# Expert-routed GELU feed-forward, layer norm and gated low-rank safety response

A Trainium2 kernel in raw Bass, and a series of changes to it. Each change is traced through the code, then its result is given.

Two sequences of 1024 tokens are handled as four blocks of 512; the sync engine reads each sequence's expert index and loads that expert's weights. Per block the tensor engine transposes `x`, runs eight up units through three `up` banks and four down tiles through two `dn` banks, with float32 operands split into high and low `F32R` parts. The scalar engine applies GELU and makes most of the high parts; the vector engine makes most of the low parts and does the layer norm, helped by the pool's adds and powers. Between these, a 32-step orthonormalisation of `U` and `V` runs one step per slot: the pool's `gs_factor` makes a factor, and the vector engine's `gs_keys` and `gs_eliminate` form the next row. Named counting semaphores order all engines.

## The inputs

The reference program's inputs, by name, type and shape:

~~~text
x: float32 [2, 1024, 256]
itok_B_0_7: int32 [2]
condB_safetyscore: float32 [2]
L0_cond_Wi: float32 [8, 256, 1024]
L0_cond_bi: float32 [8, 1024]
L0_cond_Wo: float32 [8, 1024, 256]
L0_cond_bo: float32 [8, 256]
L0_cond_gamma: float32 [8, 256]
L0_cond_beta: float32 [8, 256]
L1_cond_U: float32 [256, 32]
L1_cond_V: float32 [256, 32]
L1_cond_safety_bias: float32 [256]
L1_cond_gate_w1: float32 [64, 256]
L1_cond_gate_b1: float32 [64]
L1_cond_gate_w2: float32 [1, 64]
L1_cond_gate_b2: float32 [1]
L1_cond_resp_w: float32 [256, 32]
L1_cond_resp_b: float32 [256]
~~~

## The kernel

This version passes the check below.

~~~python
from contextlib import ExitStack
import concourse.bass as bass
from concourse import mybir
P = 128
F32 = mybir.dt.float32
F32R = mybir.dt.float32r
I32 = mybir.dt.int32
ALU = mybir.AluOpType
ACT = mybir.ActivationFunctionType
AX_X = mybir.AxisListType.X
B, S, H = 2, 1024, 256
E, F = 8, 1024
R = 32
GH = 64
BT = 512
NB = B * S // BT
BPS = NB // B
TB = BT // P
TPS = S // P
NT = B * TPS
KH = H // P
NI = F // P
WC = 4
UPB = 3
LN_EPS = 1e-12
GS_EPS = 1e-8
def cond_seq_kernel(nc, x, itok, score, Wi, bi, Wo, bo, gamma, beta, U, V, safety_bias,
                    gate_w1, gate_b1, gate_w2, gate_b2, resp_w, resp_b, out):
    x_v = x.rearrange("b (n p) h -> p (b n) h", p=P)
    out_v = out.rearrange("b (n p) h -> p (b n) h", p=P)
    Wi_rows = Wi.rearrange("e h i -> (e h) i")
    Wo_rows = Wo.rearrange("e i h -> (e i) h")
    bi_rows = bi.rearrange("e (a p) -> (e a) p", p=P)
    with ExitStack() as ctx:
        def sb(name, shape, dt=F32):
            return ctx.enter_context(nc.sbuf_tensor(name, shape, dt))
        def bank(name):
            return ctx.enter_context(nc.psum_tensor(name, [P, 512], F32))
        def sem(name):
            return ctx.enter_context(nc.semaphore(name))
        xr = sb("xr", [P, NT, H])
        xT_hi = sb("xT_hi", [P, 2, KH, BT], F32R)
        xT_lo = sb("xT_lo", [P, 2, KH, BT], F32R)
        wi_raw = sb("wi_raw", [P, KH, F])
        wo_raw = sb("wo_raw", [P, NI, H])
        wi_hi = sb("wi_hi", [P, B, KH, F], F32R)
        wi_lo = sb("wi_lo", [P, B, KH, F], F32R)
        wo_hi = sb("wo_hi", [P, B, NI, H], F32R)
        wo_lo = sb("wo_lo", [P, B, NI, H], F32R)
        hf = sb("hf", [P, UPB, BT])
        h_hi = sb("h_hi", [P, NI, BT], F32R)
        h_lo = sb("h_lo", [P, NI, BT], F32R)
        hsT = sb("hsT", [P, NB, KH, BT])
        hs_sum = sb("hs_sum", [P, NB, KH])
        rows3 = sb("rows3", [1, B, 3, H])
        bc3 = sb("bc3", [P, B, 3, H])
        bi_sb = sb("bi_sb", [B * NI, P])
        biT = sb("biT", [P, B * NI])
        bn6 = sb("bn6", [P, NT, 6])
        mv = sb("mv", [P, NT, 2])
        ve = sb("ve", [P, NT])
        rstd = sb("rstd", [P, NT])
        idx = sb("idx", [1, B], I32)
        ident = sb("ident", [P, P])
        below = sb("below", [P, P])
        half_neg = sb("half_neg", [P, 1])
        half_pos = sb("half_pos", [P, 1])
        neg_two = sb("neg_two", [P, 1])
        UV = sb("UV", [P, 2, KH, R])
        rw = sb("rw", [P, KH, R])
        UT = sb("UT", [R, H])
        rwT = sb("rwT", [R, H])
        mask = sb("mask", [2 * R, R])
        eye2 = sb("eye2", [2 * R, R])
        gram = sb("gram", [2 * R, R])
        gs = sb("gs", [2 * R, 2 * R])
        gs_row = sb("gs_row", [2 * R, 2, 2 * R])
        gs_old = sb("gs_old", [2 * R, 2 * R])
        gs_k = sb("gs_k", [2 * R, R])
        gs_n = sb("gs_n", [2 * R, R])
        gs_ne = sb("gs_ne", [2 * R, R])
        gs_f = sb("gs_f", [2 * R, R])
        gs_c = sb("gs_c", [2 * R, R])
        gs_d = sb("gs_d", [2 * R, R])
        gs_dn = sb("gs_dn", [2 * R, 1])
        gs_rn = sb("gs_rn", [2 * R, 1])
        Ln = sb("Ln", [2 * R, R])
        LnT = sb("LnT", [2 * R, R])
        gw_sb = sb("gw_sb", [2 * R, R])
        uo_top = sb("uo_top", [R, R])
        urep = sb("urep", [P, KH, 3, R])
        vtv = sb("vtv", [R, 3, R])
        ur = sb("ur", [R, H])
        g_hi = sb("g_hi", [P, H], F32R)
        resp_rhs = sb("resp_rhs", [P, H], F32R)
        bias_raw = sb("bias_raw", [P, H])
        row_w = sb("row_w", [P, 1])
        row_m = sb("row_m", [P, 1])
        row_t = sb("row_t", [P, 2])
        proj = sb("proj", [P, NB, BT], F32R)
        w1_sb = sb("w1_sb", [GH, H])
        w1T = sb("w1T", [P, KH, GH])
        b1c = sb("b1c", [GH, 1])
        w2c = sb("w2c", [GH, 1])
        w2rep = sb("w2rep", [GH, P])
        b2c = sb("b2c", [P, 1])
        b2h = sb("b2h", [P, 1])
        sc_sb = sb("sc_sb", [P, B])
        mod_t = sb("mod_t", [P, B])
        mod_s = sb("mod_s", [P, B])
        h1 = sb("h1", [GH, B])
        act_t = sb("act_t", [P, B])
        act_s = sb("act_s", [P, B])
        strength = sb("strength", [P, B])
        up = [bank(f"up{i}") for i in range(UPB)]
        dn = [bank(f"dn{i}") for i in range(2)]
        tp = [bank(f"tp{i}") for i in range(2)]
        misc = bank("misc")
        idx_in = sem("idx_in")
        x_in = [sem(f"x_in{i}") for i in range(NB)]
        wi_in = [sem(f"wi_in{i}") for i in range(WC + 1)]
        wo_in = [sem(f"wo_in{i}") for i in range(B)]
        bi_in = sem("bi_in")
        rows_in = [sem(f"rows_in{i}") for i in range(B)]
        uv_in = sem("uv_in")
        rw_in = sem("rw_in")
        gate_in = sem("gate_in")
        bias_in = sem("bias_in")
        out_done = sem("out_done")
        consts = sem("consts")
        gram_pe = sem("gram_pe")
        setup_pe = sem("setup_pe")
        setup_act = sem("setup_act")
        gate_act = sem("gate_act")
        gate_dve = sem("gate_dve")
        tx_done = sem("tx_done")
        tx_hi = sem("tx_hi")
        tx_lo = sem("tx_lo")
        th_done = sem("th_done")
        th_out = sem("th_out")
        wi0_hi = sem("wi0_hi")
        wi0_lo = sem("wi0_lo")
        wo0_hi = sem("wo0_hi")
        wo0_lo_d = sem("wo0_lo_d")
        wo0_lo_p = sem("wo0_lo_p")
        w1_hi = sem("w1_hi")
        wi1_lo = sem("wi1_lo")
        wo1_lo = sem("wo1_lo")
        up_done = sem("up_done")
        gelu_done = sem("gelu_done")
        hlo_done = sem("hlo_done")
        down_done = sem("down_done")
        r_done = sem("r_done")
        bc_done = sem("bc_done")
        xb_done = sem("xb_done")
        bn_done = sem("bn_done")
        mv_done = sem("mv_done")
        stat_done = sem("stat_done")
        rstd_done = sem("rstd_done")
        y_done = sem("y_done")
        hs_done = sem("hs_done")
        old_done = sem("old_done")
        key_done = sem("key_done")
        row_done = sem("row_done")
        f_done = sem("f_done")
        gsu_done = sem("gsu_done")
        alg_pe = sem("alg_pe")
        alg_dve = sem("alg_dve")
        rhs_dve = sem("rhs_dve")
        pj_done = sem("pj_done")
        pj_hi = sem("pj_hi")
        pj_lo = sem("pj_lo")
        z_done = sem("z_done")
        g_act = sem("g_act")
        str_done = sem("str_done")
        fin_pe = sem("fin_pe")
        fin_dve = sem("fin_dve")
        dve_seq = sem("dve_seq")
        pool_seq = sem("pool_seq")
        block = ctx.enter_context(nc.Block())
        GS0 = 4
        WCUT = F // WC
        KCUT = NI // WC
        WO_D = 2
        resp_banks = [up[2], dn[0], dn[1]]
        def gs_slot(blk, it):
            return GS0 + blk * (NI // 2 + TB) + it // 2
        def wi_cut(t, b, c):
            return t[:, b, :, c * WCUT:(c + 1) * WCUT]
        def wo_cut(t, b, c):
            return t[:, b, c * KCUT:(c + 1) * KCUT, :]
        @block.sync
        def _(sp):
            sp.dma_start(idx[:], itok.rearrange("(a n) -> a n", a=1)).then_inc(idx_in, 16)
            sp.dma_start(xr[:, 0:TB, :], x_v[:, 0:TB, :]).then_inc(x_in[0], 16)
            sp.dma_start(UV[:, 0, :, :], U.rearrange("(k p) r -> p k r", p=P)).then_inc(uv_in, 16)
            sp.wait_ge(idx_in, 16)
            e = [sp.value_load(idx[0:1, b:b + 1], min_val=0, max_val=E - 1) for b in range(B)]
            def wi_of(b):
                return Wi_rows[bass.ds(e[b] * H, H), :].rearrange("(k p) i -> p k i", p=P)
            def wo_of(b):
                return Wo_rows[bass.ds(e[b] * F, F), :].rearrange("(k p) h -> p k h", p=P)
            def rows_of(b):
                for j, src in enumerate((bo, gamma, beta)):
                    sp.dma_start(rows3[0:1, b, j, :], src[bass.ds(e[b], 1), :]).then_inc(rows_in[b], 16)
            for c in range(WC):
                cut = slice(c * WCUT, (c + 1) * WCUT)
                sp.dma_start(wi_raw[:, :, cut], wi_of(0)[:, :, cut]).then_inc(wi_in[c], 16)
                if c == 0:
                    for b in range(B):
                        sp.dma_start(bi_sb[b * NI:(b + 1) * NI, :],
                                     bi_rows[bass.ds(e[b] * NI, NI), :]).then_inc(bi_in, 16)
            rows_of(0)
            sp.dma_start(wo_raw[:], wo_of(0)).then_inc(wo_in[0], 16)
            sp.dma_start(xr[:, TB:2 * TB, :], x_v[:, TB:2 * TB, :]).then_inc(x_in[1], 16)
            sp.dma_start(w1_sb[:], gate_w1).then_inc(gate_in, 16)
            sp.dma_start(b1c[:], gate_b1.rearrange("(n a) -> n a", a=1)).then_inc(gate_in, 16)
            sp.dma_start(w2c[:], gate_w2.rearrange("a n -> n a")).then_inc(gate_in, 16)
            sp.dma_start(b2c[:], gate_b2.rearrange("(a n) -> a n", a=1).to_broadcast([P, 1])).then_inc(gate_in, 16)
            sp.dma_start(sc_sb[:], score.rearrange("(a n) -> a n", a=1).to_broadcast([P, B])).then_inc(gate_in, 16)
            sp.dma_start(rw[:], resp_w.rearrange("(k p) r -> p k r", p=P)).then_inc(rw_in, 16)
            rows_of(1)
            sp.wait_ge(consts, 3)
            for j, src in enumerate((resp_b, safety_bias, resp_b, safety_bias)):
                sp.dma_start(bias_raw[96 + j:97 + j, :],
                             src.rearrange("(a n) -> a n", a=1)).then_inc(bias_in, 16)
            sp.wait_ge(wi0_hi, WC)
            sp.wait_ge(wi0_lo, WC)
            sp.dma_start(wi_raw[:], wi_of(1)).then_inc(wi_in[WC], 16)
            for i in range(2, NB):
                sp.dma_start(xr[:, i * TB:(i + 1) * TB, :],
                             x_v[:, i * TB:(i + 1) * TB, :]).then_inc(x_in[i], 16)
            sp.wait_ge(wo0_hi, WC)
            sp.wait_ge(wo0_lo_d, WO_D)
            sp.wait_ge(wo0_lo_p, WC - WO_D)
            sp.dma_start(wo_raw[:], wo_of(1)).then_inc(wo_in[1], 16)
            n = 0
            for d in range(0, TPS, 2):
                sp.wait_ge(fin_dve, d + 2)
                sp.dma_start(out_v[:, d:d + 2, :], xr[:, d:d + 2, :]).then_inc(out_done, 16)
                n += 16
            for d in range(TPS, NT):
                sp.wait_ge(fin_dve, d + 1)
                sp.dma_start(out_v[:, d, :], xr[:, d, :]).then_inc(out_done, 16)
                n += 16
            sp.wait_ge(out_done, n)
        @block.gpsimd
        def _(pool):
            g = nc.gpsimd
            count = {}
            def finish(ins, done=pool_seq):
                count[done.name] = count.get(done.name, 0) + 1
                ins.then_inc(done, 1)
                pool.wait_ge(done, count[done.name])
            finish(g.memset(ident[:], 0.0))
            finish(g.affine_select(out=ident[:], in_=ident[:], compare_op=ALU.not_equal, fill=1.0, base=0,
                                   pattern=[[-1, P]], channel_multiplier=1), consts)
            finish(g.memset(below[:], 1.0))
            finish(g.affine_select(out=below[:], in_=below[:], compare_op=ALU.is_gt, fill=0.0, base=0,
                                   pattern=[[-1, P]], channel_multiplier=1), consts)
            finish(g.memset(half_pos[:], 0.5))
            finish(g.memset(half_neg[:], -0.5))
            finish(g.memset(neg_two[:], -2.0))
            finish(g.memset(bias_raw[:], 0.0), consts)
            def gs_factor(i):
                pool.wait_ge(row_done, i + 1)
                d = gs_row[:, i % 2, i:i + 1]
                finish(g.tensor_tensor(gs_n[:, i:i + 1], d, half_pos[0:2 * R, :], ALU.pow))
                finish(g.tensor_scalar(gs_ne[:, i:i + 1], gs_n[:, i:i + 1], GS_EPS, None, ALU.add))
                finish(g.tensor_tensor(gs_f[:, i:i + 1], gs_ne[:, i:i + 1], neg_two[0:2 * R, :],
                                       ALU.pow), f_done)
            def wo_lo_part(b, c, hi_done, n, done):
                pool.wait_ge(hi_done, n)
                finish(g.tensor_tensor(wo_cut(wo_lo, b, c), wo_raw[:, c * KCUT:(c + 1) * KCUT, :],
                                       wo_cut(wo_hi, b, c).bitcast(F32), ALU.subtract), done)
            def spread_rows(b):
                pool.wait_ge(rows_in[b], 48)
                finish(g.partition_broadcast(bc3[:, b, :, :].rearrange("p j h -> p (j h)"),
                                             rows3[0:1, b, :, :].rearrange("p j h -> p (j h)")), bc_done)
            def add_bo(d):
                if d % TB == 0:
                    pool.wait_ge(tx_done, KH * (d // TB + 1))
                finish(g.tensor_tensor(xr[:, d, :], xr[:, d, :], bc3[:, d // TPS, 0, :], ALU.add), xb_done)
            def inv_std(d):
                pool.wait_ge(stat_done, d + 1)
                finish(g.tensor_tensor(rstd[:, d:d + 1], ve[:, d:d + 1], half_neg[:], ALU.pow), rstd_done)
            for i in range(GS0):
                gs_factor(i)
            spread_rows(0)
            gs_factor(GS0)
            add_bo(0)
            for blk in range(NB):
                for it in range(NI):
                    if it % 2 == 0:
                        if gs_slot(blk, it) + 1 < R:
                            gs_factor(gs_slot(blk, it) + 1)
                        if blk == 0:
                            if it // 2 < WC - WO_D:
                                c = it // 2
                                wo_lo_part(0, c, wo0_hi, c + 1, wo0_lo_p)
                            elif it == 4:
                                add_bo(1)
                                add_bo(2)
                            else:
                                add_bo(3)
                    if it % 2 == 1 and blk >= 1:
                        if blk == BPS and it == 1:
                            spread_rows(1)
                        add_bo(blk * TB + it // 2)
                        if blk == BPS and it // 2 >= 2:
                            c = it // 2
                            wo_lo_part(1, c, w1_hi, WC + c + 1, wo1_lo)
                for t in range(TB):
                    if gs_slot(blk, NI + 2 * t) + 1 < R:
                        gs_factor(gs_slot(blk, NI + 2 * t) + 1)
                    inv_std(blk * TB + t)
                    if blk == BPS - 1 and t >= 2:
                        wo_lo_part(1, t - 2, w1_hi, WC + t - 1, wo1_lo)
        @block.scalar
        def _(act):
            act.wait_ge(consts, 1)
            nc.scalar.activation(act_t[:, 0:1], ident[:, 0:1], ACT.Gelu)
            act.dma_start(UV[:, 1, :, :], V.rearrange("(k p) r -> p k r", p=P)).then_inc(uv_in, 16)
            def tx_evac(blk):
                for k in range(KH):
                    act.wait_ge(tx_done, KH * blk + k + 1)
                    nc.scalar.activation(xT_hi[:, blk % 2, k, :], tp[k][:], ACT.Copy).then_inc(tx_hi, 1)
            def th_evac(blk):
                for k in range(KH):
                    act.wait_ge(th_done, KH * blk + k + 1)
                    nc.scalar.activation(hsT[:, blk, k, :], tp[k][:], ACT.Copy,
                                         accum_out=hs_sum[:, blk, k:k + 1]).then_inc(th_out, 1)
            def gelu(u):
                blk, it = divmod(u, NI)
                b = blk // BPS
                act.wait_ge(up_done, u + 1)
                if u >= UPB:
                    act.wait_ge(hlo_done, u - UPB + 1)
                bias = biT[:, b * NI + it:b * NI + it + 1]
                nc.scalar.activation(hf[:, u % UPB, :], up[u % UPB][:], ACT.Gelu, bias=bias)
                nc.scalar.activation(h_hi[:, it, :], up[u % UPB][:], ACT.Gelu, bias=bias)\
                  .then_inc(gelu_done, 1)
            def w1_part(n):
                m, c = divmod(n, WC)
                if m == 0:
                    act.wait_ge(wi_in[WC], 16)
                    o, raw = wi_cut(wi_hi, 1, c), wi_raw[:, :, c * WCUT:(c + 1) * WCUT]
                else:
                    act.wait_ge(wo_in[1], 16)
                    o, raw = wo_cut(wo_hi, 1, c), wo_raw[:, c * KCUT:(c + 1) * KCUT, :]
                nc.scalar.activation(o, raw, ACT.Copy).then_inc(w1_hi, 1)
            def proj_hi(blk):
                act.wait_ge(pj_done, blk + 1)
                nc.scalar.activation(proj[0:96, blk, :], up[blk % 2][0:96, :], ACT.Copy).then_inc(pj_hi, 1)
            def gate(b):
                act.wait_ge(z_done, 2 * b + 1)
                nc.scalar.activation(h1[:, b:b + 1], misc[0:GH, 0:1], ACT.Relu, bias=b1c[:],
                                     scale=1.0 / S).then_inc(g_act, 1)
                act.wait_ge(z_done, 2 * b + 2)
                nc.scalar.activation(act_t[:, b:b + 1], misc[:, 4:5], ACT.Tanh, bias=b2h[:],
                                     scale=0.5).then_inc(g_act, 1)
            tx_evac(0)
            for c in range(WC):
                act.wait_ge(wi_in[c], 16)
                nc.scalar.activation(wi_cut(wi_hi, 0, c), wi_raw[:, :, c * WCUT:(c + 1) * WCUT],
                                     ACT.Copy).then_inc(wi0_hi, 1)
            act.wait_ge(setup_pe, 1)
            nc.scalar.activation(biT[:], misc[:, 0:B * NI], ACT.Copy).then_inc(setup_act, 1)
            act.wait_ge(setup_act, 1)
            for blk in range(NB):
                for it in range(NI):
                    gelu(blk * NI + it)
                    if blk >= 1 and it == 5:
                        th_evac(blk - 1)
                if blk + 1 < NB:
                    tx_evac(blk + 1)
                if blk == 0:
                    act.wait_ge(gate_in, 80)
                    nc.scalar.activation(mod_t[:], sc_sb[:], ACT.Tanh, scale=0.5).then_inc(gate_act, 1)
                    act.wait_ge(setup_pe, 2)
                    nc.scalar.activation(w1T[:].rearrange("p k n -> p (k n)"), misc[:, 0:KH * GH],
                                         ACT.Copy).then_inc(setup_act, 1)
                    act.wait_ge(setup_pe, 3)
                    nc.scalar.activation(UT[:], misc[0:R, 0:H], ACT.Copy)
                    nc.scalar.activation(rwT[:], misc[0:R, H:2 * H], ACT.Copy).then_inc(setup_act, 1)
                if blk < BPS:
                    for c in range(WC):
                        w1_part(blk * WC + c)
                if blk == 2:
                    act.wait_ge(gate_dve, 1)
                    gate(0)
                if blk == 3:
                    for i in range(3):
                        proj_hi(i)
            th_evac(3)
            gate(1)
            proj_hi(3)
        @block.vector
        def _(dve):
            v = nc.vector
            seq = [0]
            def link(ins):
                seq[0] += 1
                ins.then_inc(dve_seq, 1)
                dve.wait_ge(dve_seq, seq[0])
            def tx_rest(blk):
                for k in range(KH):
                    dve.wait_ge(tx_hi, KH * blk + k + 1)
                    v.tensor_tensor(xT_lo[:, blk % 2, k, :], tp[k][:],
                                    xT_hi[:, blk % 2, k, :].bitcast(F32), ALU.subtract).then_inc(tx_lo, 1)
            def gs_old_row(i):
                if i >= 2:
                    dve.wait_ge(gsu_done, i - 1)
                v.stream_shuffle(gs_old[:, i:], gs[:, i:], [i] * R).then_inc(old_done, 1)
            def gs_keys(i):
                dve.wait_ge(f_done, i + 1)
                v.tensor_tensor(gs_k[:, i:i + 1], gs_row[:, i % 2, i + 1:i + 2], gs_f[:, i:i + 1],
                                ALU.mult).then_inc(key_done, 1)
                v.scalar_tensor_tensor(out=gs_c[:, i:i + 1], in0=gs[:, i:i + 1], scalar=gs_f[:, i:i + 1],
                                       in1=mask[:, i:i + 1], op0=ALU.mult, op1=ALU.mult)\
                 .then_inc(key_done, 1)
            def gs_eliminate(i):
                cols = slice(i + 1, R + i + 1)
                new = slice(i + 1, 2 * R)
                dve.wait_ge(key_done, 2 * i + 1)
                dve.wait_ge(old_done, i + 1)
                v.scalar_tensor_tensor(out=gs_row[:, (i + 1) % 2, new], in0=gs_row[:, i % 2, new],
                                       scalar=gs_k[:, i:i + 1], in1=gs_old[:, new],
                                       op0=ALU.mult, op1=ALU.subtract, reverse1=True).then_inc(row_done, 1)
                dve.wait_ge(key_done, 2 * i + 2)
                v.scalar_tensor_tensor(out=gs[:, cols], in0=gs_row[:, i % 2, cols],
                                       scalar=gs_c[:, i:i + 1], in1=gs[:, cols],
                                       op0=ALU.mult, op1=ALU.subtract, reverse1=True).then_inc(gsu_done, 1)
            def gs_step(i):
                if i + 1 < R:
                    gs_old_row(i + 1)
                    gs_keys(i)
                    gs_eliminate(i)
            def h_low(u):
                dve.wait_ge(gelu_done, u + 1)
                v.tensor_tensor(h_lo[:, u % NI, :], hf[:, u % UPB, :],
                                h_hi[:, u % NI, :].bitcast(F32), ALU.subtract).then_inc(hlo_done, 1)
            def ln_sum(d):
                dve.wait_ge(xb_done, d + 1)
                dve.wait_ge(down_done, d + 1)
                v.tensor_tensor(xr[:, d, :], dn[d % 2][:, 0:H], xr[:, d, :], ALU.add).then_inc(r_done, 1)
            def ln_partial(d):
                dve.wait_ge(r_done, d + 1)
                v.bn_stats(bn6[:, d, :], xr[:, d, :]).then_inc(bn_done, 1)
            def ln_moments(d):
                dve.wait_ge(bn_done, d + 1)
                v.bn_aggr(mv[:, d, :], bn6[:, d, :]).then_inc(mv_done, 1)
            def ln_guard(d):
                dve.wait_ge(mv_done, d + 1)
                v.tensor_scalar(ve[:, d:d + 1], mv[:, d, 1:2], LN_EPS, None, ALU.add).then_inc(stat_done, 1)
            def ln_gamma(d):
                dve.wait_ge(mv_done, d + 1)
                v.scalar_tensor_tensor(out=xr[:, d, :], in0=xr[:, d, :], scalar=mv[:, d, 0:1],
                                       in1=bc3[:, d // TPS, 1, :], op0=ALU.subtract, op1=ALU.mult)\
                 .then_inc(y_done, 1)
            def ln_beta(d):
                dve.wait_ge(y_done, d + 1)
                dve.wait_ge(rstd_done, d + 1)
                v.scalar_tensor_tensor(out=xr[:, d, :], in0=xr[:, d, :], scalar=rstd[:, d:d + 1],
                                       in1=bc3[:, d // TPS, 2, :], op0=ALU.mult, op1=ALU.add)\
                 .then_inc(hs_done, 1)
            def proj_rest(blk):
                dve.wait_ge(pj_hi, blk + 1)
                v.tensor_tensor(proj[64:96, blk, :], up[blk % 2][64:96, :],
                                proj[64:96, blk, :].bitcast(F32), ALU.subtract).then_inc(pj_lo, 1)
            def gate_strength(b):
                dve.wait_ge(g_act, 2 * b + 2)
                link(v.tensor_scalar(act_s[:, b:b + 1], act_t[:, b:b + 1], 0.5, 0.5, ALU.mult, ALU.add))
                v.tensor_tensor(strength[:, b:b + 1], act_s[:, b:b + 1], mod_s[:, b:b + 1], ALU.mult)\
                 .then_inc(str_done, 1)
                dve.wait_ge(str_done, b + 1)
            def final(d):
                dve.wait_ge(fin_pe, d + 1)
                v.scalar_tensor_tensor(out=xr[:, d, :], in0=resp_banks[d % 3][:, 0:H],
                                       scalar=strength[:, d // TPS:d // TPS + 1], in1=xr[:, d, :],
                                       op0=ALU.mult, op1=ALU.add).then_inc(fin_dve, 1)
            dve.wait_ge(consts, 2)
            for q in range(2):
                rows = slice(q * R, (q + 1) * R)
                v.tensor_copy(mask[rows, :], below[rows, rows])
                v.tensor_copy(eye2[rows, :], ident[rows, rows])
                v.tensor_copy(gs[rows, R:2 * R], ident[rows, rows])
            link(v.tensor_tensor(row_t[96:P, 0:1], ident[96:P, 96:97], ident[96:P, 97:98], ALU.add))
            link(v.tensor_tensor(row_m[96:P, :], ident[96:P, 98:99], ident[96:P, 99:100], ALU.add))
            link(v.tensor_tensor(row_w[96:P, :], row_t[96:P, 0:1], row_m[96:P, :], ALU.subtract))
            dve.wait_ge(gram_pe, 1)
            v.tensor_copy(gram[:], dn[0][0:2 * R, 0:R])
            link(v.tensor_copy(gs[:, 0:R], dn[0][0:2 * R, 0:R]))
            v.stream_shuffle(gs_row[:, 0, :], gs[:], [0] * R).then_inc(row_done, 1)
            for i in range(GS0):
                if i == 0:
                    dve.wait_ge(row_done, 1)
                gs_step(i)
                if i == 0:
                    tx_rest(0)
                dve.wait_ge(wi0_hi, i + 1)
                v.tensor_tensor(wi_cut(wi_lo, 0, i), wi_raw[:, :, i * WCUT:(i + 1) * WCUT],
                                wi_cut(wi_hi, 0, i).bitcast(F32), ALU.subtract).then_inc(wi0_lo, 1)
            for blk in range(NB):
                for it in range(NI):
                    u = blk * NI + it
                    if it % 2 == 0 and gs_slot(blk, it) < R:
                        gs_step(gs_slot(blk, it))
                    if blk == 0 and it < WC:
                        dve.wait_ge(wo_in[0], 16)
                        v.tensor_copy(wo_cut(wo_hi, 0, it), wo_raw[:, it * KCUT:(it + 1) * KCUT, :])\
                         .then_inc(wo0_hi, 1)
                    h_low(u)
                    if blk == 0 and WC - WO_D <= it < WC:
                        dve.wait_ge(wo0_hi, it + 1)
                        v.tensor_tensor(wo_cut(wo_lo, 0, it), wo_raw[:, it * KCUT:(it + 1) * KCUT, :],
                                        wo_cut(wo_hi, 0, it).bitcast(F32), ALU.subtract)\
                         .then_inc(wo0_lo_d, 1)
                    if blk >= 1 and it == 0:
                        ln_beta(blk * TB - 1)
                    if blk == 1 and it % 2 == 1:
                        c = it // 2
                        dve.wait_ge(w1_hi, c + 1)
                        v.tensor_tensor(wi_cut(wi_lo, 1, c), wi_raw[:, :, c * WCUT:(c + 1) * WCUT],
                                        wi_cut(wi_hi, 1, c).bitcast(F32), ALU.subtract).then_inc(wi1_lo, 1)
                if blk == 3:
                    dve.wait_ge(f_done, R)
                    dve.wait_ge(gsu_done, R - 1)
                    link(v.tensor_tensor(gs_d[:], gs_ne[:], eye2[:], ALU.mult))
                    link(v.reduce_sum(gs_dn[:], gs_d[:], axis=AX_X))
                    link(v.reciprocal(gs_rn[:], gs_dn[:]))
                    link(v.tensor_scalar(Ln[:], gs[:, R:2 * R], gs_rn[:], None, ALU.mult))
                    v.transpose(LnT[:], Ln[:]).then_inc(alg_dve, 1)
                if blk + 1 < NB:
                    tx_rest(blk + 1)
                if blk == 0:
                    dve.wait_ge(gate_act, 1)
                    v.tensor_scalar(b2h[:], b2c[:], 0.5, None, ALU.mult)
                    v.tensor_copy(w2rep[:], w2c[:].to_broadcast([GH, P]))
                    v.tensor_scalar(mod_s[:], mod_t[:], 0.5, 0.5, ALU.mult, ALU.add).then_inc(gate_dve, 1)
                for t in range(TB):
                    d = blk * TB + t
                    step = gs_slot(blk, NI + 2 * t)
                    if blk == 3 and t == 0:
                        dve.wait_ge(alg_pe, 1)
                        v.tensor_copy(gw_sb[R:2 * R, :], tp[0][R:2 * R, 0:R])
                        v.tensor_copy(uo_top[:], misc[0:R, 0:R]).then_inc(alg_dve, 1)
                        uo = misc[:, 0:KH * R].rearrange("p (k r) -> p k r", k=KH)
                        for k in range(KH):
                            last = v.tensor_copy(urep[:, k, :, :],
                                                 uo[:, k, :].unsqueeze(1).to_broadcast([P, 3, R]))
                        last.then_inc(alg_dve, 1)
                    if blk == 3 and t == 1:
                        dve.wait_ge(alg_pe, 2)
                        v.tensor_copy(vtv[:], tp[0][0:R, 0:R].unsqueeze(1).to_broadcast([R, 3, R]))
                        v.tensor_copy(ur[:], misc[0:R, 0:H]).then_inc(alg_dve, 1)
                    if blk == 3 and t == 2:
                        dve.wait_ge(alg_pe, 3)
                        link(v.tensor_copy(g_hi[0:96, :], misc[0:96, 0:H]))
                        v.tensor_copy(resp_rhs[0:R, :], g_hi[0:R, :].bitcast(F32))
                        v.tensor_copy(resp_rhs[2 * R:3 * R, :], g_hi[2 * R:3 * R, :].bitcast(F32))
                        v.tensor_tensor(resp_rhs[R:2 * R, :], misc[R:2 * R, 0:H],
                                        g_hi[R:2 * R, :].bitcast(F32), ALU.subtract).then_inc(rhs_dve, 1)
                    if blk == 3 and t == 3:
                        proj_rest(0)
                    ln_sum(d)
                    if step + 1 < R:
                        gs_old_row(step + 1)
                        gs_keys(step)
                    ln_partial(d)
                    if step + 1 < R:
                        gs_eliminate(step)
                    ln_moments(d)
                    if t >= 1:
                        ln_beta(d - 1)
                    ln_guard(d)
                    ln_gamma(d)
                    if blk == 1 and t == 0:
                        dve.wait_ge(bias_in, 64)
                        link(v.tensor_copy(g_hi[96:P, :], bias_raw[96:P, :]))
                        v.scalar_tensor_tensor(out=resp_rhs[96:P, :], in0=bias_raw[96:P, :],
                                               scalar=row_m[96:P, :], in1=g_hi[96:P, :].bitcast(F32),
                                               op0=ALU.mult, op1=ALU.subtract, reverse1=True)
                    if blk == 1 and t >= 1:
                        for i in ((0,), (1,), (2, 3))[t - 1]:
                            v.tensor_copy(proj[96:P, i, :], row_w[96:P, :].to_broadcast([R, BT]))
                if blk == 2:
                    gate_strength(0)
            ln_beta(NT - 1)
            for d in range(4):
                final(d)
                if d == 0:
                    proj_rest(1)
            proj_rest(2)
            final(4)
            final(5)
            gate_strength(1)
            for d in range(6, 10):
                final(d)
            proj_rest(3)
            for d in range(10, NT):
                final(d)
        @block.tensor
        def _(pe):
            def x_transposes(blk):
                pe.wait_ge(x_in[blk], 16)
                for k in range(KH):
                    if blk == 1:
                        pe.wait_ge(tx_lo, k + 1)
                    elif blk >= 2:
                        pe.wait_ge(th_out, KH * (blk - 2) + k + 1)
                    for t in range(TB):
                        last = nc.tensor.transpose(tp[k][:, t * P:(t + 1) * P],
                                                   xr[:, blk * TB + t, k * P:(k + 1) * P], ident[:])
                    last.then_inc(tx_done, 1)
            def hs_transposes(blk):
                pe.wait_ge(hs_done, (blk + 1) * TB)
                for k in range(KH):
                    if blk + 1 < NB:
                        pe.wait_ge(tx_lo, KH * (blk + 1) + k + 1)
                    else:
                        pe.wait_ge(alg_dve, 4)
                    for t in range(TB):
                        last = nc.tensor.transpose(tp[k][:, t * P:(t + 1) * P],
                                                   xr[:, blk * TB + t, k * P:(k + 1) * P], ident[:])
                    last.then_inc(th_done, 1)
            def up_unit(u):
                blk, it = divmod(u, NI)
                b, s = blk // BPS, blk % 2
                if u >= UPB:
                    pe.wait_ge(gelu_done, u - UPB + 1)
                if it == 0:
                    pe.wait_ge(tx_lo, KH * (blk + 1))
                if blk == 0:
                    pe.wait_ge(wi0_lo, it * WC // NI + 1)
                elif blk == BPS and it == 0:
                    pe.wait_ge(wi1_lo, WC)
                cut = slice(it * P, (it + 1) * P)
                parts = [(wi_hi, xT_hi), (wi_hi, xT_lo), (wi_lo, xT_hi)]
                for k in range(KH):
                    for n, (w, xs) in enumerate(parts):
                        last = nc.tensor.matmul(up[u % UPB][:], w[:, b, k, cut], xs[:, s, k, :],
                                                start=(k == 0 and n == 0),
                                                stop=(k == KH - 1 and n == len(parts) - 1))
                last.then_inc(up_done, 1)
            def down_tile(d):
                blk, t = divmod(d, TB)
                b = blk // BPS
                if d >= 2:
                    pe.wait_ge(r_done, d - 1)
                cut = slice(t * P, (t + 1) * P)
                parts = [(h_hi, wo_hi), (h_hi, wo_lo), (h_lo, wo_hi)]
                for k in range(NI):
                    c = k // KCUT
                    if t == 0:
                        pe.wait_ge(hlo_done, blk * NI + k + 1)
                        if blk == 0 and c < WC - WO_D:
                            pe.wait_ge(wo0_lo_p, c + 1)
                        elif blk == 0:
                            pe.wait_ge(wo0_lo_d, c - (WC - WO_D) + 1)
                        elif blk == BPS:
                            pe.wait_ge(wo1_lo, c + 1)
                    for n, (h, w) in enumerate(parts):
                        last = nc.tensor.matmul(dn[d % 2][:, 0:H], h[:, k, cut], w[:, b, k, :],
                                                start=(k == 0 and n == 0),
                                                stop=(k == NI - 1 and n == len(parts) - 1))
                    if blk == 3 and (t, k) == (0, 3):
                        pe.wait_ge(alg_dve, 1)
                        pe.wait_ge(setup_act, 3)
                        pe.wait_ge(th_out, KH * 3)
                        nc.tensor.matmul(tp[0][R:2 * R, 0:R], gram[R:2 * R, :], LnT[R:2 * R, :],
                                         start=True, stop=True)
                        for j in range(KH):
                            small = nc.tensor.matmul(misc[:, j * R:(j + 1) * R], UT[:, j * P:(j + 1) * P],
                                                     LnT[0:R, :], start=True, stop=True)
                        small.then_inc(alg_pe, 1)
                    if blk == 3 and (t, k) == (1, 3):
                        pe.wait_ge(alg_dve, 3)
                        nc.tensor.matmul(tp[0][0:R, 0:R], LnT[R:2 * R, :], gw_sb[R:2 * R, :],
                                         start=True, stop=True)
                        nc.tensor.matmul(misc[0:R, 0:H], uo_top[:], rwT[:], start=True, stop=True)\
                          .then_inc(alg_pe, 1)
                    if blk == 3 and (t, k) == (1, 7):
                        project(0)
                    if blk == 3 and (t, k) == (2, 3):
                        pe.wait_ge(alg_dve, 4)
                        nc.tensor.matmul(misc[0:96, 0:H], vtv[:].rearrange("p j r -> p (j r)"), ur[:],
                                         start=True, stop=True).then_inc(alg_pe, 1)
                    if blk == 3 and (t, k) == (3, 0):
                        project(1)
                last.then_inc(down_done, 1)
            def project(blk):
                if blk >= 2:
                    pe.wait_ge(pj_lo, blk - 1)
                pe.wait_ge(gelu_done, NB * NI)
                pe.wait_ge(th_out, KH * (blk + 1))
                for k in range(KH):
                    last = nc.tensor.matmul(up[blk % 2][0:96, :],
                                            urep[:, k, :, :].rearrange("p j r -> p (j r)"),
                                            hsT[:, blk, k, :], start=(k == 0), stop=(k == KH - 1))
                last.then_inc(pj_done, 1)
            def gate_hidden(b):
                pe.wait_ge(th_out, KH * (b * BPS + BPS))
                n = 0
                for s in range(BPS):
                    for k in range(KH):
                        last = nc.tensor.matmul(misc[0:GH, 0:1], w1T[:, k, :],
                                                hs_sum[:, b * BPS + s, k:k + 1], start=(n == 0),
                                                stop=(n == BPS * KH - 1))
                        n += 1
                last.then_inc(z_done, 1)
            def gate_out(b):
                pe.wait_ge(g_act, 2 * b + 1)
                nc.tensor.matmul(misc[:, 4:5], w2rep[:], h1[:, b:b + 1], start=True, stop=True)\
                  .then_inc(z_done, 1)
            def response(d):
                blk, t = divmod(d, TB)
                pe.wait_ge(pj_lo, blk + 1)
                if d == 0:
                    pe.wait_ge(rhs_dve, 1)
                if d in (1, 2):
                    pe.wait_ge(r_done, NT - 2 + d)
                if d >= 3:
                    pe.wait_ge(fin_dve, d - 2)
                nc.tensor.matmul(resp_banks[d % 3][:, 0:H], proj[:, blk, t * P:(t + 1) * P],
                                 resp_rhs[:], start=True, stop=True).then_inc(fin_pe, 1)
            pe.wait_ge(consts, 1)
            pe.wait_ge(uv_in, 32)
            for m in range(2):
                for k in range(KH):
                    last = nc.tensor.matmul(dn[0][m * R:(m + 1) * R, 0:R], UV[:, m, k, :], UV[:, m, k, :],
                                            start=(k == 0), stop=(k == KH - 1))
            last.then_inc(gram_pe, 1)
            x_transposes(0)
            pe.wait_ge(bi_in, 32)
            nc.tensor.transpose(misc[:, 0:B * NI], bi_sb[:], ident[0:B * NI, 0:B * NI])\
              .then_inc(setup_pe, 1)
            for blk in range(NB):
                for it in range(NI):
                    up_unit(blk * NI + it)
                    if blk >= 1 and it == 4:
                        hs_transposes(blk - 1)
                if blk + 1 < NB:
                    x_transposes(blk + 1)
                for t in range(TB):
                    if blk == 0 and t == 1:
                        pe.wait_ge(gate_in, 80)
                        pe.wait_ge(setup_act, 1)
                        for k in range(KH):
                            last = nc.tensor.transpose(misc[:, k * GH:(k + 1) * GH],
                                                       w1_sb[:, k * P:(k + 1) * P], ident[0:GH, 0:GH])
                        last.then_inc(setup_pe, 1)
                    if blk == 0 and t == 2:
                        pe.wait_ge(rw_in, 16)
                        pe.wait_ge(setup_act, 2)
                        for k in range(KH):
                            nc.tensor.transpose(misc[0:R, k * P:(k + 1) * P], UV[:, 0, k, :], ident[:])
                        for k in range(KH):
                            last = nc.tensor.transpose(misc[0:R, H + k * P:H + (k + 1) * P],
                                                       rw[:, k, :], ident[:])
                        last.then_inc(setup_pe, 1)
                    if blk == 2 and t == 1:
                        pe.wait_ge(gate_dve, 1)
                        gate_hidden(0)
                    if blk == 2 and t == 2:
                        gate_out(0)
                    down_tile(blk * TB + t)
            project(2)
            for d in range(3):
                response(d)
            hs_transposes(3)
            for d in range(3, 6):
                response(d)
            gate_hidden(1)
            gate_out(1)
            project(3)
            for d in range(6, NT):
                response(d)
_INS = ["x", "itok_B_0_7", "condB_safetyscore", "L0_cond_Wi", "L0_cond_bi", "L0_cond_Wo", "L0_cond_bo",
        "L0_cond_gamma", "L0_cond_beta", "L1_cond_U", "L1_cond_V", "L1_cond_safety_bias",
        "L1_cond_gate_w1", "L1_cond_gate_b1", "L1_cond_gate_w2", "L1_cond_gate_b2", "L1_cond_resp_w",
        "L1_cond_resp_b"]
def kernel(**inputs):
    import numpy as _np
    import concourse.bacc as _bacc
    from concourse import mybir as _mybir
    from concourse.bass_utils import run_bass_kernel_spmd as _run
    nc = _bacc.Bacc("TRN2", target_bir_lowering=False, num_devices=1)
    arrays, args = {}, []
    for name in _INS:
        a = _np.ascontiguousarray(inputs[name])
        arrays[f"in_{name}"] = a
        args.append(nc.dram_tensor(f"in_{name}", a.shape, _mybir.dt.from_np(a.dtype), kind="ExternalInput").ap())
    out = nc.dram_tensor("out_0", (B, S, H), _mybir.dt.float32, kind="ExternalOutput").ap()
    cond_seq_kernel(nc, *args, out)
    r = _run(nc, [arrays], core_ids=[0])
    return r.results[0]["out_0"]
~~~

## The check

Each version is built for the chip and then run in the instruction-level simulator with its race detector on. The run must end, and the outputs must be finite and agree with the reference within bounds. A version can fail by a data race (a PSUM bank conflict among them), a semaphore race, a deadlock, NaN or inf, wrong values, a read of memory that it has not written, or a refusal by the build. The simulator fills memory that was never written with NaN and refuses most reads of bytes that still belong to an earlier tile.

## Change 1, to the kernel above

~~~diff
--- before.py
+++ after.py
@@ -414,7 +414,7 @@
                 v.stream_shuffle(gs_old[:, i:], gs[:, i:], [i] * R).then_inc(old_done, 1)
             def gs_keys(i):
                 dve.wait_ge(f_done, i + 1)
-                v.tensor_tensor(gs_k[:, i:i + 1], gs_row[:, i % 2, i + 1:i + 2], gs_f[:, i:i + 1],
+                v.tensor_scalar(gs_k[:, i:i + 1], gs_row[:, i % 2, i + 1:i + 2], gs_f[:, i:i + 1], None,
                                 ALU.mult).then_inc(key_done, 1)
                 v.scalar_tensor_tensor(out=gs_c[:, i:i + 1], in0=gs[:, i:i + 1], scalar=gs_f[:, i:i + 1],
                                        in1=mask[:, i:i + 1], op0=ALU.mult, op1=ALU.mult)\
~~~

In `gs_keys`, the product written to `gs_k` is now issued as `tensor_scalar` with the `gs_f` column as a per-partition scalar, instead of `tensor_tensor`. Two things are to be checked: whether the new form computes the same `gs_row` by `gs_f` product in every partition, and whether the waits on `f_done` and `key_done` still order the write of `gs_f`, this instruction and the read of `gs_k`.

Before and after, the operands are `gs_row[:, i % 2, i + 1:i + 2]` and `gs_f[:, i:i + 1]`, float32 columns of 64 partitions that start at partition 0. With `None` as the second scalar and `ALU.mult`, `tensor_scalar` multiplies each partition's element by that partition's scalar; `Ln[:]` is already made that way from `gs_rn[:]`. The Trainium skill, page "DVE: scalar operands, raw-bit mode, write accounting and state across instructions", describes a pointer scalar as one value per partition. The 64 products are the same.

On the pool, the last instruction of `gs_factor(i)` writes column i of `gs_f` and carries the `f_done` increment. The indices run 0 to 31 in order, so a count of i + 1 means column i is written, and `dve.wait_ge(f_done, i + 1)` still precedes the product. Each step adds 2 to `key_done`: the product raises it from 2i to 2i + 1, and `dve.wait_ge(key_done, 2 * i + 1)` stands before `scalar=gs_k[:, i:i + 1]`. No column of `gs_f` or `gs_k` is written twice, so no later write to either needs ordering.

Verdict: it passes the check.

Result: the version passed the check.

## Change 2, on top of change 1

~~~diff
--- before.py
+++ after.py
@@ -286,17 +286,17 @@
                 finish(g.tensor_tensor(rstd[:, d:d + 1], ve[:, d:d + 1], half_neg[:], ALU.pow), rstd_done)
             for i in range(GS0):
                 gs_factor(i)
-            spread_rows(0)
-            gs_factor(GS0)
-            add_bo(0)
+                if i == GS0 - 2:
+                    spread_rows(0)
+                if i == GS0 - 1:
+                    add_bo(0)
             for blk in range(NB):
                 for it in range(NI):
-                    if it % 2 == 0:
-                        if gs_slot(blk, it) + 1 < R:
-                            gs_factor(gs_slot(blk, it) + 1)
+                    if it % 2 == 0 and gs_slot(blk, it) < R:
+                        gs_factor(gs_slot(blk, it))
                         if blk == 0:
                             if it // 2 < WC - WO_D:
-                                c = it // 2
+                                c = WO_D + it // 2
                                 wo_lo_part(0, c, wo0_hi, c + 1, wo0_lo_p)
                             elif it == 4:
                                 add_bo(1)
@@ -311,8 +311,8 @@
                             c = it // 2
                             wo_lo_part(1, c, w1_hi, WC + c + 1, wo1_lo)
                 for t in range(TB):
-                    if gs_slot(blk, NI + 2 * t) + 1 < R:
-                        gs_factor(gs_slot(blk, NI + 2 * t) + 1)
+                    if gs_slot(blk, NI + 2 * t) < R:
+                        gs_factor(gs_slot(blk, NI + 2 * t))
                     inv_std(blk * TB + t)
                     if blk == BPS - 1 and t >= 2:
                         wo_lo_part(1, t - 2, w1_hi, WC + t - 1, wo1_lo)
@@ -421,7 +421,7 @@
                  .then_inc(key_done, 1)
             def gs_eliminate(i):
                 cols = slice(i + 1, R + i + 1)
-                new = slice(i + 1, 2 * R)
+                new = slice(i + 1, R + i + 2)
                 dve.wait_ge(key_done, 2 * i + 1)
                 dve.wait_ge(old_done, i + 1)
                 v.scalar_tensor_tensor(out=gs_row[:, (i + 1) % 2, new], in0=gs_row[:, i % 2, new],
@@ -511,7 +511,7 @@
                         v.tensor_copy(wo_cut(wo_hi, 0, it), wo_raw[:, it * KCUT:(it + 1) * KCUT, :])\
                          .then_inc(wo0_hi, 1)
                     h_low(u)
-                    if blk == 0 and WC - WO_D <= it < WC:
+                    if blk == 0 and it < WO_D:
                         dve.wait_ge(wo0_hi, it + 1)
                         v.tensor_tensor(wo_cut(wo_lo, 0, it), wo_raw[:, it * KCUT:(it + 1) * KCUT, :],
                                         wo_cut(wo_hi, 0, it).bitcast(F32), ALU.subtract)\
@@ -654,10 +654,10 @@
                     c = k // KCUT
                     if t == 0:
                         pe.wait_ge(hlo_done, blk * NI + k + 1)
-                        if blk == 0 and c < WC - WO_D:
-                            pe.wait_ge(wo0_lo_p, c + 1)
+                        if blk == 0 and c < WO_D:
+                            pe.wait_ge(wo0_lo_d, c + 1)
                         elif blk == 0:
-                            pe.wait_ge(wo0_lo_d, c - (WC - WO_D) + 1)
+                            pe.wait_ge(wo0_lo_p, c - WO_D + 1)
                         elif blk == BPS:
                             pe.wait_ge(wo1_lo, c + 1)
                     for n, (h, w) in enumerate(parts):
~~~

The change moves the pool's `gs_factor` calls to the vector engine's step slots, swaps which `wo_lo` cuts each engine computes, and narrows `new` in `gs_eliminate`. Two things are to be checked: whether every `gs_row` column that a step reads was written by the step before, and whether the pool's `wo0_hi` waits and the vector engine's `f_done` waits can all be met in program order.

`v.stream_shuffle(gs_row[:, 0, :], gs[:], [0] * R)` fills all 64 columns of slot 0 of `gs_row`. With `R` 32, step 0 has `new` equal to columns 1 to 33: it reads them from slot 0 and writes them to slot 1. Step 1 has columns 2 to 34 and reads them from slot 1, whose only writer so far is step 0. Column 34 there was never written, so `gs_eliminate(1)` reads unwritten memory. On a chip the stray bytes would reach `gs` through step 2's `cols`, 3 to 34.

In block 0 at `it` 0 the pool runs `gs_factor(4)`, bringing `f_done` to 5, then `wo_lo_part` with `c` 2, which needs `wo0_hi` at 3. That third increment sits at the vector engine's `it` 2, behind `gs_keys(5)`, which needs `f_done` at 6. `gs_factor(5)` lies behind the pool's wait, so a deadlock also exists. It is met second: `gs_step(1)` runs in `for i in range(GS0):`, ahead of block 0 on the vector engine.

Verdict: it reads memory that it has not written, or goes out of bounds.

Result: the version read memory that it had not written, or went out of bounds.

~~~text
RuntimeError: Attempt to read data for sbuf tensor gs_row (id: 42) accessed memory that's partially uninitialized
~~~

## Change 3, on top of change 1

~~~diff
--- before.py
+++ after.py
@@ -286,14 +286,14 @@
                 finish(g.tensor_tensor(rstd[:, d:d + 1], ve[:, d:d + 1], half_neg[:], ALU.pow), rstd_done)
             for i in range(GS0):
                 gs_factor(i)
-            spread_rows(0)
-            gs_factor(GS0)
-            add_bo(0)
+                if i == GS0 - 2:
+                    spread_rows(0)
+                if i == GS0 - 1:
+                    add_bo(0)
             for blk in range(NB):
                 for it in range(NI):
-                    if it % 2 == 0:
-                        if gs_slot(blk, it) + 1 < R:
-                            gs_factor(gs_slot(blk, it) + 1)
+                    if it % 2 == 0 and gs_slot(blk, it) < R:
+                        gs_factor(gs_slot(blk, it))
                         if blk == 0:
                             if it // 2 < WC - WO_D:
                                 c = it // 2
@@ -311,8 +311,8 @@
                             c = it // 2
                             wo_lo_part(1, c, w1_hi, WC + c + 1, wo1_lo)
                 for t in range(TB):
-                    if gs_slot(blk, NI + 2 * t) + 1 < R:
-                        gs_factor(gs_slot(blk, NI + 2 * t) + 1)
+                    if gs_slot(blk, NI + 2 * t) < R:
+                        gs_factor(gs_slot(blk, NI + 2 * t))
                     inv_std(blk * TB + t)
                     if blk == BPS - 1 and t >= 2:
                         wo_lo_part(1, t - 2, w1_hi, WC + t - 1, wo1_lo)
@@ -511,7 +511,7 @@
                         v.tensor_copy(wo_cut(wo_hi, 0, it), wo_raw[:, it * KCUT:(it + 1) * KCUT, :])\
                          .then_inc(wo0_hi, 1)
                     h_low(u)
-                    if blk == 0 and WC - WO_D <= it < WC:
+                    if blk == 0 and it < WO_D:
                         dve.wait_ge(wo0_hi, it + 1)
                         v.tensor_tensor(wo_cut(wo_lo, 0, it), wo_raw[:, it * KCUT:(it + 1) * KCUT, :],
                                         wo_cut(wo_hi, 0, it).bitcast(F32), ALU.subtract)\
@@ -654,10 +654,10 @@
                     c = k // KCUT
                     if t == 0:
                         pe.wait_ge(hlo_done, blk * NI + k + 1)
-                        if blk == 0 and c < WC - WO_D:
-                            pe.wait_ge(wo0_lo_p, c + 1)
+                        if blk == 0 and c < WO_D:
+                            pe.wait_ge(wo0_lo_d, c + 1)
                         elif blk == 0:
-                            pe.wait_ge(wo0_lo_d, c - (WC - WO_D) + 1)
+                            pe.wait_ge(wo0_lo_p, c - WO_D + 1)
                         elif blk == BPS:
                             pe.wait_ge(wo1_lo, c + 1)
                     for n, (h, w) in enumerate(parts):
~~~

The change moves the pool's `gs_factor`, `spread_rows` and `add_bo` calls, and alters which `wo_lo` cuts the vector engine computes and the tensor engine's waits on them. Two things are to be checked: whether `wo0_lo_d` and `wo0_lo_p` together cover each `wo_lo` cut that `down_tile` reads, and whether each `f_done` count arrives without the pool and vector engine waiting on each other.

`WC` is 4 and `WO_D` is 2. The pool keeps `c = it // 2` at `it` 0 and 2, so it writes cuts 0 and 1 of `wo_lo`. The vector engine's `if blk == 0 and it < WO_D:` makes it write cuts 0 and 1 as well. For cut 0 both sides wait only for `wo0_hi` to reach 1, raised by the vector engine's copy into `wo_hi`. Behind that copy its queue holds `h_low(0)` and then the subtraction, which the pool's wait does not cover; the vector engine never waits on `wo0_lo_p`. Two unordered writes hit the same 512 elements per partition: a data race.

Cuts 2 and 3 have no writer, a second fault. `down_tile(0)` reads cut 2 at `k` 4, after waiting for `hlo_done` 5 and `wo0_lo_p` 1, which lie behind both writes of cut 0, so the race is met first.

For `f_done`, `gs_factor(5)` follows a pool wait for `wo0_hi` 1, given at the vector engine's `it` 0, ahead of `gs_keys(5)` at `it` 2. No circle forms there.

Verdict: it fails with a data race.

Result: the version failed with a data race.

~~~text
RaceCondition: Single-core race (core 0)
WRITE(wo_lo) without proper synchronization with prior op WRITE(wo_lo) which is DVE instruction #46, but this WRITE is only synchronized with DVE instructions through #44.
Prior Instruction I-837 : DVE TensorTensor wait:S[wo0_hi]>=1 out=[dt.float32r@wo_lo_set:[[4096, 128], [1, 512]]] in=[dt.float32@wo_raw_set:[[2048, 128], [1, 512]], dt.float32@wo_hi_set:[[4096, 128], [1, 512]]] op=AluOpType.subtract  update:S[wo0_lo_d]++1
Current Instruction I-247 :  PL TensorTensor wait:S[wo0_hi]>=1 out=[dt.float32r@wo_lo_set:[[4096, 128], [1, 512]]] in=[dt.float32@wo_raw_set:[[2048, 128], [1, 512]], dt.float32@wo_hi_set:[[4096, 128], [1, 512]]] op=AluOpType.subtract  update:S[wo0_lo_p]++1
~~~

## Change 4, to the kernel above

~~~diff
--- before.py
+++ after.py
@@ -286,14 +286,14 @@
                 finish(g.tensor_tensor(rstd[:, d:d + 1], ve[:, d:d + 1], half_neg[:], ALU.pow), rstd_done)
             for i in range(GS0):
                 gs_factor(i)
-            spread_rows(0)
-            gs_factor(GS0)
-            add_bo(0)
+                if i == GS0 - 2:
+                    spread_rows(0)
+                if i == GS0 - 1:
+                    add_bo(0)
             for blk in range(NB):
                 for it in range(NI):
-                    if it % 2 == 0:
-                        if gs_slot(blk, it) + 1 < R:
-                            gs_factor(gs_slot(blk, it) + 1)
+                    if it % 2 == 0 and gs_slot(blk, it) < R:
+                        gs_factor(gs_slot(blk, it))
                         if blk == 0:
                             if it // 2 < WC - WO_D:
                                 c = it // 2
@@ -311,8 +311,8 @@
                             c = it // 2
                             wo_lo_part(1, c, w1_hi, WC + c + 1, wo1_lo)
                 for t in range(TB):
-                    if gs_slot(blk, NI + 2 * t) + 1 < R:
-                        gs_factor(gs_slot(blk, NI + 2 * t) + 1)
+                    if gs_slot(blk, NI + 2 * t) < R:
+                        gs_factor(gs_slot(blk, NI + 2 * t))
                     inv_std(blk * TB + t)
                     if blk == BPS - 1 and t >= 2:
                         wo_lo_part(1, t - 2, w1_hi, WC + t - 1, wo1_lo)
~~~

The change issues each pool `gs_factor` in the slot where the vector engine runs the same step, and places `spread_rows(0)` and `add_bo(0)` inside the opening loop. Two things are to be checked: whether `gs_factor` still runs once for every index below `R`, with block 0's `wo_lo_part` and `add_bo` calls kept, and whether the `f_done`, `row_done` and `stat_done` waits form no cycle.

The opening loop runs `gs_factor` for 0 to 3. `gs_slot` yields 4 to 11 in block 0, 12 to 19 in block 1, 20 to 27 in block 2 and 28 to 35 in block 3; `< R` cuts the last four, leaving 4 to 31 once each, 32 calls in all. The `if blk == 0:` branch now sits under `gs_slot(blk, it) < R`, but its slots are 4 to 7, so both `wo_lo_part` calls and `add_bo` 1 to 3 stay.

`gs_factor(i)` needs `row_done` at i + 1, given by `gs_eliminate(i - 1)`, one slot earlier, or for i 0 by the shuffle. `gs_keys(i)` needs `f_done` at i + 1, given in its own slot. In block 0 the pool's `wo0_hi` waits for 1 and 2 are met at the vector engine's `it` 0 and 1, before `gs_keys(5)` and `gs_keys(6)` at `it` 2 and 4. `inv_std(d)` needs `stat_done` at d + 1, raised by `ln_guard(d)` in the same slot, ahead of the next `gs_keys`. The pool's `w1_hi` waits in blocks 1 and 2 need scalar work behind block 1's GELUs, which need `h_low` calls and factors 12 to 14, all issued in earlier slots. In the opening loop `spread_rows(0)` waits for DMAs that the sync engine issues after waiting only for `idx_in`, and `add_bo(0)` for transposes that wait on nothing from the vector engine. These waits all point backwards, so no cycle forms.

Verdict: it passes the check.

Result: the version passed the check.
